# A change to a kernel

A Trainium2 kernel in raw Bass. Each change is traced through the code before it is run; then its result is given, and at the end why.

## The inputs

From the reference program:

~~~python
kernel_name = 'mk_flamingo_gated_d2_seqx_r4_02cdb5'
~~~

The reference program's inputs, by name, type and shape:

~~~text
x: float32 [16, 256, 256]
ctx_1024: float32 [16, 256, 256]
mask_B_ik0: int32 [16]
g_xattn: float32 [2]
g_ffn: float32 [2]
L0_xattn_Wq: float32 [256, 256]
L0_xattn_Wk: float32 [256, 256]
L0_xattn_Wv: float32 [256, 256]
L0_xattn_bv: float32 [256]
L0_xattn_Wo: float32 [256, 256]
L0_xattn_bo: float32 [256]
L0_ffn_gate_w: float32 [8, 256]
L0_ffn_up_w: float32 [8, 256, 256]
L0_ffn_up_b: float32 [8, 256]
L0_ffn_down_w: float32 [8, 256, 256]
L0_ffn_down_b: float32 [8, 256]
L0_ffn_sh_up_w: float32 [256, 256]
L0_ffn_sh_up_b: float32 [256]
L0_ffn_sh_down_w: float32 [256, 256]
L0_ffn_sh_down_b: float32 [256]
L1_xattn_W_q: float32 [256, 256]
L1_xattn_W_k: float32 [256, 256]
L1_xattn_W_v: float32 [256, 256]
L1_xattn_W_o: float32 [256, 256]
L1_ffn_Wp: float32 [256, 256]
L1_ffn_sim_matrix: float32 [8, 256]
L1_ffn_temperature: float32 []
L1_ffn_W1: float32 [8, 256, 1024]
L1_ffn_b1: float32 [8, 1024]
L1_ffn_W2: float32 [8, 1024, 256]
L1_ffn_b2: float32 [8, 256]
~~~

## The kernel

This version passes the check below. Parts that the changes do not touch are left out, as marked.

~~~python
# ... lines 1 to 4 stand in the diff
F32 = mybir.dt.float32
BF16 = mybir.dt.bfloat16
I32 = mybir.dt.int32
U32 = mybir.dt.uint32
ALU = mybir.AluOpType
ACT = mybir.ActivationFunctionType
AX_X = mybir.AxisListType.X
LN_EPS = 1e-5
CAUSAL_FILL = -1e30
NEG_HI, NEG_LO = -999424.0, -576.0
class Step:
    def __init__(self, pair, off, count):
        self.pair, self.off, self.count = pair, off, count
    def at(self, d):
        return self.pair * 2 + (self.off + d)
    def half(self, d):
        return self.pair + (self.off + d) // 2
    def par(self, d):
        return (self.off + d) % 2
    def has(self, d):
        return not isinstance(self.pair, int) or 0 <= self.at(d) < self.count
# ... lines 26 to 39 stand in the diff
    if isinstance(value, int) and value <= 0:
        return
    eng.wait_ge(sem, value + base)
def wait_apart(eng, sem, value, met, met_value):
    if not isinstance(value, int):
        value = eng.snap(value)
    eng.wait_ge(met, met_value)
    eng.wait_ge(sem, value)
class Resident:
    def __init__(self, nc, ctx, tokens, width):
        def sb(name, shape, dt):
            return ctx.enter_context(nc.sbuf_tensor(name, shape, dt))
        self.x = sb("x_rows", [P, tokens // P, width], F32)
# ... lines 53 to 56 left out
        self.y_sent = [[ctx.enter_context(nc.semaphore(f"y_sent{layer}{n}")) for n in range(2)] for layer in range(2)]
# ... lines 58 to 64 left out
def setup_phase(nc, keep, g_xattn, g_ffn):
    with ExitStack() as ctx:
# ... lines 67 to 88 left out
def attention_phase(nc, keep, layer, x_in, ctx_in, lens, weights, biases, scratch):
    B, S, D = ctx_in.shape
    H, HD = 16, D // 16
# ... lines 92 to 94 left out
    RUNS = (((0, 1, 2), 0), ((0, 1), 1), ((0,), 2))
    STACK = HD * sum(len(qs) for qs, _ in RUNS)
    MASK_ROWS = 0 if causal else 2
    MAX_ROW = STACK + MASK_ROWS
# ... lines 99 to 107 left out
    with ExitStack() as ctx:
        def sb(name, shape, dt=F32):
            return ctx.enter_context(nc.sbuf_tensor(tag + name, shape, dt))
        def pair(name, shape, dt=F32):
            return [sb(f"{name}{n}", shape, dt) for n in range(2)]
        def sem(name):
            s = ctx.enter_context(nc.semaphore(tag + name))
            all_sems.append(s)
            return s
# ... lines 117 to 121 left out
        ctx_rows = pair("ctx_rows", [P, TC, D])
        xn = pair("xn", [P, TC, D])
        xn_t = pair("xn_t", [P, KC, S])
        ctx_t = pair("ctx_t", [P, KC, S])
# ... lines 126 to 131 left out
        qk = pair("qk", [P, 2 * KC, S])
        rest = sb("rest", [P, 2 * KC, S])
        parts = pair("parts", [P, 2 * KC, 3, S], BF16)
        q_stack = pair("q_stack", [P, H, S], BF16)
        k_stack = pair("k_stack", [P, H, S], BF16)
        v_ones = pair("v_ones", [P, TC, H, VW])
# ... lines 138 to 140 left out
        max_t = pair("max_t", [3 * H, S], BF16)
# ... lines 142 to 148 left out
        heads_t = pair("heads_t", [P, GROUPS, S])
# ... lines 150 to 154 left out
        else:
            lens_i = sb("lens_i", [P, B], I32)
            lens_f = sb("lens_f", [P, B])
            iota_t = sb("iota_t", [P, S])
            neg_col = sb("neg_col", [P, 1])
            valid = sb("valid", [P, S])
            mask_row = pair("mask_row", [P, S], BF16)
        stage = [ctx.enter_context(nc.psum_tensor(f"{tag}stage{n}", [P, 512], F32)) for n in range(2)]
        scores = [ctx.enter_context(nc.psum_tensor(f"{tag}scores{n}", [P, 512], F32)) for n in range(2)]
        scores_t = [ctx.enter_context(nc.psum_tensor(f"{tag}scores_t{n}", [P, 512], F32)) for n in range(2)]
        pv = [ctx.enter_context(nc.psum_tensor(f"{tag}pv{n}", [P, 512], F32)) for n in range(2)]
        w_loaded = sem("w_loaded")
# ... lines 167 to 172 stand in the diff
        wo_cleared = sem("wo_cleared")
        wo_spread = sem("wo_spread")
        x_loaded = sems("x_loaded")
        ctx_loaded = sems("ctx_loaded")
        stats_done = sem("stats_done")
        mean_done = sem("mean_done")
        eps_added = sem("eps_added")
        rstd_done = sem("rstd_done")
# ... lines 181 to 211 left out
        mixed_ready = sem("mixed_ready")
        recip_done = sem("recip_done")
        recip_copied = sem("recip_copied")
        den_picked = sem("den_picked")
        recip_spread = sem("recip_spread")
        heads_t_ready = sem("heads_t_ready")
        o_done = sem("o_done")
        x_updated = sem("x_updated")
# ... lines 220 to 226 stand in the diff
        def _(sp):
            for n, w in enumerate(weights):
                sp.dma_start(w_rows[:, n], w.rearrange("(c p) d -> p c d", p=P)).then_inc(w_loaded, 16)
            if causal:
                bv, bo = biases
                for c in range(TC):
                    sp.dma_start(bv_rows[:, c], bv.rearrange("(a d) -> a d", a=1).to_broadcast((P, D))).then_inc(consts_loaded, 16)
                sp.dma_start(bo_rows[:], bo.rearrange("(a d) -> a d", a=1).to_broadcast((P, D))).then_inc(consts_loaded, 16)
# ... lines 235 to 239 left out
            sp.wait_ge(consts_ready, N_READY)
            def step(i):
                if i.has(5):
                    need(sp, stats_done, i.at(3) + 1)
                    sp.dma_start(keep.x[:, bass.ds(i.at(5) * TC, TC), :], x_tiles[i.at(5)]).then_inc(x_loaded[i.par(5)], 16)
                if i.has(4):
                    need(sp, ctx_turned, i.at(2) + 1)
                    sp.dma_start(ctx_rows[i.par(4)][:], ctx_tiles[i.at(4)]).then_inc(ctx_loaded[i.par(4)], 16)
                if i.has(2):
                    p = i.par(2)
                    need(sp, parts_ready, i.at(2) + 1)
                    sp.dma_start(scratch[p].rearrange("n j p s -> p (n j) s"), parts[p][:].rearrange("p n j s -> p (n j) s")).then_inc(parts_stored[p], 16)
                    need(sp, parts_stored[p], (i.half(2) + 1) * 16)
                    for half in range(2):
                        need(sp, scores_t_done, i.at(0) * H + HH * (half + 1))
                        hs = slice(half * HH, half * HH + HH)
                        row = 0
                        for qs, k in RUNS:
                            rows = slice(row, row + HD * len(qs))
                            row = rows.stop
                            q_src = scratch[p][half, qs[0]:qs[-1] + 1].rearrange("j (d h) s -> (j d) (h s)", d=HD)
                            k_src = scratch[p][KC + half, k:k + 1].rearrange("a (d h) s -> a d (h s)", d=HD)
                            sp.dma_start(q_stack[p][rows, hs, :].rearrange("r h s -> r (h s)"), q_src).then_inc(stacked[half][p], 16)
                            sp.dma_start(k_stack[p][rows, hs, :].rearrange("r h s -> r (h s)"),
                                         k_src.to_broadcast((len(qs), HD, HH * S))).then_inc(stacked[half][p], 16)
                        if not causal:
                            row = mask_row[p][STACK:STACK + 2, :].unsqueeze(1).to_broadcast((2, HH, S))
                            sp.dma_start(k_stack[p][STACK:STACK + 2, hs, :], row).then_inc(stacked[half][p], 16)
            pipeline(sp, step, B, FIRST, LAST, HEAD, TAIL)
# ... lines 269 to 274 stand in the diff
            pool.wait_ge(wo_cleared, 2)
            nc.gpsimd.affine_select(out=den_rows[:], in_=den_rows[:], compare_op=ALU.not_equal, fill=1.0,
                                    base=-HD, pattern=[[-VW, GH]], channel_multiplier=1).then_inc(wo_cleared, 1)
            nc.gpsimd.memset(minus_half[:], -0.5).then_inc(consts_step, 1)
            if causal:
                nc.gpsimd.memset(mask_st[:], 0.0).then_inc(consts_step, 1)
                nc.gpsimd.memset(mask_ts[:], 0.0).then_inc(consts_step, 1)
                pool.wait_ge(consts_step, 3)
                nc.gpsimd.affine_select(out=mask_st[:], in_=mask_st[:], compare_op=ALU.is_gt, fill=CAUSAL_FILL,
# ... lines 284 to 290 left out
            else:
# ... lines 292 to 295 left out
                nc.gpsimd.memset(neg_col[STACK:STACK + 1, :], NEG_HI).then_inc(consts_step, 1)
                pool.wait_ge(consts_step, 4)
            nc.gpsimd.memset(var_eps[:], 1.0).then_inc(consts_ready, 1)
            def rstd_of(b, base):
# ... lines 300 to 303 left out
                if causal:
# ... lines 305 to 307 left out
                    rows = keep.x[:, bass.ds(b * TC, TC), :] if not isinstance(b, int) else keep.x[:, b * TC:b * TC + TC, :]
                    nc.gpsimd.tensor_tensor(rows, rows, bo_rows[:].unsqueeze(1).to_broadcast((P, TC, D)), ALU.add).then_inc(x_biased, 1)
            rstd_of(0, 0)
            def step(i):
                if i.has(4):
                    rstd_of(i.at(4), 0)
            pipeline(pool, step, B, FIRST, LAST, HEAD, TAIL)
        @block.vector
# ... lines 316 to 322 stand in the diff
            if causal:
                nc.vector.tensor_scalar(bo_rows[:], bo_rows[:], keep.tanh_gates[:, gate_col:gate_col + 1], None, ALU.mult).then_inc(bo_gated, 1)
            else:
                nc.vector.tensor_copy(lens_f[:], lens_i[:]).then_inc(bo_gated, 1)
                dve.wait_ge(bo_gated, 1)
            def ln_stats(b, n, x_par):
                dve.wait_ge(x_loaded[x_par], (n + 1) * 16)
                for c in range(TC):
# ... lines 331 to 352 left out
            def evac_k(i):
# ... lines 354 to 358 left out
                else:
                    n = bass.ds(b, 1)
# ... lines 361 to 363 left out
                    nc.vector.tensor_scalar(mask_row[p][STACK:STACK + 2, :], iota_t[STACK:STACK + 2, :], lens_f[STACK:STACK + 2, n],
                                            neg_col[STACK:STACK + 2, :], ALU.is_ge, ALU.mult).then_inc(valid_done, 1)
# ... lines 366 to 369 left out
            def step(i):
# ... lines 371 to 384 left out
                def update_x():
# ... lines 386 to 389 left out
                    rows = keep.x[:, bass.ds(b * TC, TC), :].rearrange("p c d -> p (c d)")
# ... lines 391 to 445 left out
            pipeline(dve, step, B, FIRST, LAST, HEAD, TAIL)
        @block.scalar
        def _(act):
# ... lines 449 to 483 left out
            def step(i):
# ... lines 485 to 489 left out
                if i.has(0):
# ... lines 491 to 495 left out
                    for j in range(3):
                        act.dma_start(q_stack[p][MAX_ROW + j:MAX_ROW + j + 1, :, :],
# ... lines 498 to 522 left out
            pipeline(act, step, B, FIRST, LAST, HEAD, TAIL)
        @block.tensor
        def _(pe):
# ... lines 526 to 544 left out
            pe.wait_ge(consts_ready, N_READY)
# ... lines 546 to 579 left out
            def front(i):
# ... lines 581 to 588 left out
                if i.has(0):
                    wait_apart(pe, max_ready, i.at(0) + 1, consts_ready, N_READY)
# ... lines 591 to 629 left out
            def score_head(i, h):
# ... lines 631 to 634 left out
                bank, q, k = scores[h % 2], q_stack[p], k_stack[p]
                rows = slice(0, STACK + MASK_ROWS)
# ... lines 637 to 646 left out
            def score_head_t(i, h):
# ... lines 648 to 651 left out
                bank, q, k = scores_t[h % 2], q_stack[p], k_stack[p]
# ... lines 653 to 663 left out
            def mix_group(i, g):
# ... lines 665 to 671 left out
                for t in range(TC):
                    first, col = (t * P, t * S) if causal else (0, t * S)
                    for n in range(GH):
                        h = g * GH + n
                        last = nc.tensor.matmul(bank[n * VW:(n + 1) * VW, at + first:at + S], v_ones[p][:, t, h, :],
                                                probs[h % NP][:, col:col + S - first], start=(t == 0), stop=(t == TC - 1),
                                                tile_position=(0, n * VW))
                last.then_inc(pv_done, 1)
            def step(i):
                front(i)
                between = {}
                if i.has(-1):
                    between |= {2: project_heads}
                if i.has(1):
                    between |= {5: project_v}
                if i.has(3):
                    between |= {8: turn_xn, 10: turn_ctx}
                for h in range(H):
                    if i.has(1):
                        score_head(i, h)
                    if i.has(0):
                        score_head_t(i, h)
                        if h % GH == 1 and h > GH:
                            mix_group(i, h // GH - 1)
                    if h in between:
                        between[h](i)
                if i.has(0):
                    mix_group(i, GROUPS - 1)
            pipeline(pe, step, B, FIRST, LAST, HEAD, TAIL)
    clear_semaphores(nc, all_sems)
TS = 256
TT = TS // P
ROW = 258
EXPERTS = 8
def region_rows(tokens):
# ... lines 707 to 714 stand in the diff
        def sb(name, shape, dt=F32):
            return ctx.enter_context(nc.sbuf_tensor(tag + name, shape, dt))
        def sem(name):
# ... lines 718 to 725 stand in the diff
        self.up_bias = sb("up_bias", [P, EXPERTS * F // P])
        self.pad_rows = sb("pad_rows", [P, TT, ROW])
        self.pad_slot = sb("pad_slot", [P, EXPERTS, TT], U32)
        self.up = [sb(f"up{n}", [P, D // P, F]) for n in range(2)]
        self.down = [sb(f"down{n}", [P, F // P, D]) for n in range(2)]
        self.down_bias = sb("down_bias", [P, EXPERTS, D])
        self.w_loaded = [sem(f"w_loaded{n}") for n in range(2)]
        self.bias_loaded = sem("bias_loaded")
    def load_weights(self, eng, up_w, down_w, e, n):
        eng.dma_start(self.up[n][:], up_w[e].rearrange("(c p) f -> p c f", p=P)).then_inc(self.w_loaded[n], 16)
        eng.dma_start(self.down[n][:], down_w[e].rearrange("(c p) d -> p c d", p=P)).then_inc(self.w_loaded[n], 16)
def route_phase(nc, keep, routed, layer, F, up_w, up_b, down_w, down_b, gate, shared, xs, x_acc):
    NT = keep.x.shape[1]
    D = keep.x.shape[2]
    C, KC = 2, D // P
    S = C * P
    NB = NT // C
    tokens = NT * P
# ... lines 744 to 750 stand in the diff
    tag = f"r{layer}_"
    J = tokens // TS
    all_sems = []
    with ExitStack() as ctx:
        def sb(name, shape, dt=F32):
            return ctx.enter_context(nc.sbuf_tensor(tag + name, shape, dt))
        def sem(name):
            s = ctx.enter_context(nc.semaphore(tag + name))
            all_sems.append(s)
            return s
# ... lines 761 to 793 left out
        pad_rows = routed.pad_rows
        pad_offset = sb("pad_offset", [P, TT])
        pad_slot_f = sb("pad_slot_f", [P, E, TT])
        pad_slot = routed.pad_slot
        count = sb("count", [P, E])
# ... lines 799 to 801 left out
        ends = sb("ends", [P, E])
        tile_iota = sb("tile_iota", [P, tiles])
        past = sb("past", [P, tiles, E])
        past_tiles = sb("past_tiles", [P, tiles, E])
        region = sb("region", [P, tiles])
        first_tile = sb("first_tile", [P, tiles])
        in_region = sb("in_region", [P, tiles])
        row_f = sb("row_f", [P, tiles])
        group_f = sb("group_f", [P, tiles])
# ... lines 811 to 834 left out
        def bank(name):
            return ctx.enter_context(nc.psum_tensor(tag + name, [P, 512], F32))
# ... lines 837 to 844 left out
        consts_ready = sem("consts_ready")
# ... lines 846 to 886 left out
        acc_tiles = x_acc[0:tokens, :].rearrange("(n c p) d -> n p c d", c=C, p=P)
        N_LOADS = 6 if soft else 4
        FIRST, LAST, HEAD, TAIL = -3, NB - 1, 5, 4
# ... lines 890 to 892 left out
        def _(sp):
# ... lines 894 to 899 left out
                sp.dma_start(sh_up_b_rows[:], sh_up_b.rearrange("(c p) -> c p", p=P)).then_inc(w_loaded, 16)
                sp.dma_start(sh_down_bias[:], sh_down_b.rearrange("(a d) -> a d", a=1).to_broadcast((P, D))).then_inc(w_loaded, 16)
            else:
                wp, sim, temperature = gate
                sp.dma_start(wp_rows[:], wp.rearrange("(c p) d -> p c d", p=P)).then_inc(w_loaded, 16)
                sp.dma_start(sim_rows[:], sim).then_inc(w_loaded, 16)
                sp.dma_start(temp[:], temperature.rearrange("(a d) -> a d", a=1).to_broadcast((P, 1))).then_inc(w_loaded, 16)
            for e in range(2):
# ... lines 908 to 918 stand in the diff
                    sp.dma_start(acc_tiles[b], keep.x[:, bass.ds(b * C, C), :]).then_inc(x_stored, 16)
                n_stores += NB
            else:
                sp.dma_start(x_acc[0:tokens, :].rearrange("(n p) d -> p n d", p=P), keep.x[:]).then_inc(x_stored, 16)
                n_stores += 1
            sp.wait_ge(x_stored, n_stores * 16)
        @block.gpsimd
        def _(pool):
# ... lines 927 to 933 left out
            nc.gpsimd.iota(tile_iota[:], pattern=[[1, tiles]], base=0, channel_multiplier=0, allow_small_or_imprecise_dtypes=True)
            nc.gpsimd.iota(full_steps[:], pattern=[[TS, J]], base=0, channel_multiplier=0,
# ... lines 936 to 944 left out
            nc.gpsimd.iota(pad_rows[:, :, D + 1], pattern=[[P, TT]], base=tokens, channel_multiplier=1,
                           allow_small_or_imprecise_dtypes=True).then_inc(consts_step, 1)
            pool.wait_ge(consts_step, 6)
            nc.gpsimd.memset(rstd[:], 1.0).then_inc(consts_ready, 1)
# ... lines 949 to 959 left out
            def bias_x(b):
# ... lines 961 to 963 left out
                x_rows = keep.x[:, bass.ds(b * C, C), :]
                nc.gpsimd.tensor_tensor(x_rows, x_rows, sh_down_bias[:].unsqueeze(1).to_broadcast((P, C, D)), ALU.add).then_inc(x_biased, 1)
            def step(i):
                b, p = i.at(0), i.par(0)
                if i.has(3):
                    add_eps(i.at(3))
                    rstd_of(i.at(3))
                if i.has(0):
                    pool.wait_ge(rows_ready, b + 1)
                    pool.wait_ge(rows_copied, b + 1)
                if soft:
                    if i.has(2):
                        bias_x(i.at(2))
                elif i.has(1):
                    pool.wait_ge(ss_floored, i.at(1) + 1)
                    nc.gpsimd.tensor_tensor(proj_rnorm[:], proj_ss_min[:], minus_half[:], ALU.pow).then_inc(rnorm_done, 1)
                if i.has(0):
                    for k in range(2):
                        for c in range(C):
                            pool.indirect_dma_start(out=xs, out_offset=bass.IndirectOffsetOnAxis(ap=slot[p][:, k, c:c + 1], axis=0),
                                                    in_=rows[p][:, k, c, :], in_offset=None).then_inc(rows_sent[p], 16)
            pipeline(pool, step, NB, FIRST, LAST, HEAD, TAIL)
# ... lines 986 to 988 left out
        def _(dve):
            dve.wait_ge(consts_ready, 1)
# ... lines 991 to 1017 left out
            def step(i):
                b, p = i.at(0), i.par(0)
                if i.has(2):
                    ln_apply(i)
                if i.has(0):
                    dve.wait_ge(gate_done, b + 1)
                    if soft:
                        nc.vector.tensor_copy(scores[:], gated[p][0][:, 0:C * E].rearrange("p (c e) -> p c e", c=C)).then_inc(scores_ready, 1)
                    else:
                        dve.wait_ge(rnorm_done, b + 1)
                        for c in range(C):
                            last = nc.vector.tensor_scalar(scores[:, c, :], gated[p][c][:, D:D + E], proj_rnorm[:, c:c + 1], temp_recip[:, 0:1], ALU.mult, ALU.mult)
                        last.then_inc(scores_ready, 1)
                if i.has(3):
                    ln(i.at(3))
                if i.has(0):
                    choose(i)
                elif i.has(3):
                    dve.wait_ge(stats_done, i.at(3) + 1)
                    ln_mean(i.at(3))
                if not soft and i.has(1):
                    floor_ss(i.at(1))
                if i.has(0):
                    place_rows(i)
            def choose(i):
                b, p = i.at(0), i.par(0)
                wait_apart(dve, scores_ready, b + 1, consts_ready, 1)
# ... lines 1045 to 1047 left out
                wait_apart(dve, top_done, b + 1, consts_ready, 1)
# ... lines 1049 to 1088 left out
                nc.vector.tensor_copy(rows[p][:, :, :, D + 1], token_ids[:, bass.ds(b * C, C)].unsqueeze(1).to_broadcast((P, 2, C)))
            def place_rows(i):
# ... lines 1091 to 1103 left out
                if soft:
                    dve.wait_ge(sh_down_done, b + 1)
                    dve.wait_ge(x_biased, b + 1)
                    x_rows = keep.x[:, bass.ds(b * C, C), :].rearrange("p c d -> p (c d)")
                    nc.vector.scalar_tensor_tensor(out=x_rows, in0=sh_y[:], scalar=keep.tanh_gates[:, gate_col:gate_col + 1],
                                                   in1=x_rows, op0=ALU.mult, op1=ALU.add).then_inc(x_updated, 1)
            pipeline(dve, step, NB, FIRST, LAST, HEAD, TAIL)
# ... lines 1111 to 1115 left out
            dve.wait_ge(counted, NB)
            tail_step(nc.vector.tensor_tensor(pad_slot_f[:], next_row[:].unsqueeze(2).to_broadcast((P, E, TT)),
                                              pad_offset[:].unsqueeze(1).to_broadcast((P, E, TT)), ALU.add))
            nc.vector.tensor_copy(pad_slot[:], pad_slot_f[:])
            tail_step(nc.vector.tensor_tensor(count[:], next_row[:], region_start[:], ALU.subtract))
            tail_step(nc.vector.tensor_tensor(beyond[:], count[:].unsqueeze(2).to_broadcast((P, E, J)),
                                              full_steps[:].unsqueeze(1).to_broadcast((P, E, J)), ALU.is_gt))
            tail_step(nc.vector.reduce_sum(n_tiles[:], beyond[:], AX_X))
# ... lines 1124 to 1129 stand in the diff
            tail_step(nc.vector.tensor_tensor(past_tiles[:], past[:], n_tiles[:].unsqueeze(1).to_broadcast((P, tiles, E)), ALU.mult))
            tail_step(nc.vector.reduce_sum(first_tile[:], past_tiles[:], AX_X))
            tail_step(nc.vector.tensor_tensor(in_region[:], tile_iota[:], first_tile[:], ALU.subtract))
            tail_step(nc.vector.tensor_scalar(row_f[:], region[:], float(R), None, ALU.mult))
            tail_step(nc.vector.scalar_tensor_tensor(out=row_f[:], in0=in_region[:], scalar=float(TS), in1=row_f[:], op0=ALU.mult, op1=ALU.add))
            nc.vector.tensor_copy(routed.tile_row[:], row_f[:])
            tail_step(nc.vector.tensor_tensor(group_f[:], past[:, :, E - 1], in_region[:], ALU.mult))
            tail_step(nc.vector.tensor_tensor(group_f[:], group_f[:], region[:], ALU.add))
            nc.vector.tensor_copy(routed.tile_group[:, 0:1], group_f[:, 0:1])
            nc.vector.tensor_copy(routed.tile_group[:, 1:1 + tiles], group_f[:])
            nc.vector.tensor_scalar(routed.tile_group[:, 1 + tiles:2 + tiles], group_f[:, tiles - 1:tiles], 1.0, None, ALU.add)
            tail_step(nc.vector.tensor_scalar(region[:], region[:], float(E - 1), None, ALU.min))
            nc.vector.tensor_copy(routed.tile_expert[:, 0:1], region[:, 0:1])
            nc.vector.tensor_copy(routed.tile_expert[:, 1:1 + tiles], region[:])
        @block.scalar
        def _(act):
            act.wait_ge(prep_turned, 1)
            nc.scalar.activation(routed.up_bias[:], ranked[:, 0:E * FC], ACT.Copy).then_inc(prep_copied, 1)
# ... lines 1148 to 1161 left out
            def step(i):
                if i.has(0):
                    b, p = i.at(0), i.par(0)
                    act.wait_ge(xn_ready, b + 1)
                    need(act, rows_sent[p], i.half(0) * 16 * 2 * C)
                    nc.scalar.activation(rows[p][:, :, :, 0:D], xn[p][:].unsqueeze(1).to_broadcast((P, 2, C, D)), ACT.Copy).then_inc(rows_copied, 1)
                    act.wait_ge(below_done, b + 1)
                    nc.scalar.activation(exps[:], below_top[:], ACT.Exp).then_inc(exps_done, 1)
                if i.has(1):
                    b, p = i.at(1), i.par(1)
                    if soft:
                        act.wait_ge(sh_up_done, b + 1)
                        need(act, sh_down_done, b)
                        for fc in range(KC):
                            last = nc.scalar.activation(sh_hidden[:, fc, :], sh_h[:, fc * S:(fc + 1) * S], ACT.Silu, bias=sh_up_bias[:, fc:fc + 1])
                        last.then_inc(sh_hidden_ready, 1)
                    else:
                        act.wait_ge(gate_done, b + 1)
                        need(act, ss_floored, b)
                        for c in range(C):
                            last = nc.scalar.activation(proj_sq[:, c, :], gated[p][c][:, 0:D], ACT.Square, accum_out=proj_ss[:, c:c + 1])
                        last.then_inc(ss_done, 1)
                if i.has(2):
                    act.wait_ge(xn_turned, i.at(2) + 1)
                    nc.scalar.activation(xn_t[:].rearrange("p k s -> p (k s)"), turned[:], ACT.Copy).then_inc(xn_t_ready, 1)
            pipeline(act, step, NB, FIRST, LAST, HEAD, TAIL)
        @block.tensor
        def _(pe):
# ... lines 1190 to 1215 left out
            pe.wait_ge(consts_ready, 1)
# ... lines 1217 to 1261 left out
            def step(i):
                if soft and i.has(0):
                    shared_down(i)
                if i.has(1):
                    gate_block(i)
                if i.has(0):
                    rank(i)
                if i.has(2):
                    turn(i)
            pipeline(pe, step, NB, FIRST, LAST, HEAD, TAIL)
    clear_semaphores(nc, all_sems)
def expert_phase(nc, keep, routed, layer, F, act_func, up_w, down_w, xs, x_acc):
    D = keep.x.shape[2]
    tokens = keep.x.shape[1] * P
    E = EXPERTS
    KC, FC = D // P, F // P
    tiles = tile_count(tokens)
    tag = f"e{layer}_"
    PER_BANK = 512 // TS
    N_BANKS = max(1, FC // PER_BANK)
    all_sems = []
    with ExitStack() as ctx:
        def sb(name, shape, dt=F32):
            return ctx.enter_context(nc.sbuf_tensor(tag + name, shape, dt))
        def sem(name):
            s = ctx.enter_context(nc.semaphore(tag + name))
            all_sems.append(s)
            return s
        up, down, down_bias = routed.up, routed.down, routed.down_bias
        xs_rows = [sb(f"xs_rows{n}", [P, TT, ROW]) for n in range(2)]
        xs_t = [sb(f"xs_t{n}", [P, KC, TS]) for n in range(2)]
        hidden = sb("hidden", [P, FC, TS])
# ... lines 1294 to 1297 left out
        def bank(name):
            return ctx.enter_context(nc.psum_tensor(tag + name, [P, 512], F32))
# ... lines 1300 to 1302 left out
        bias_loaded, w_loaded = routed.bias_loaded, routed.w_loaded
        pads_sent = keep.pads_sent[layer]
        xs_loaded = [sem(f"xs_loaded{n}") for n in range(2)]
        xs_turned = sem("xs_turned")
        xs_t_ready = sem("xs_t_ready")
        up_done = sem("up_done")
        hidden_ready = sem("hidden_ready")
        y_done = sem("y_done")
        bias_added = sem("bias_added")
        y_ready = sem("y_ready")
# ... lines 1313 to 1324 stand in the diff
                if isinstance(t, int) and t < 4:
                    with sp.If(group_of(sp, t + 1) > group_of(sp, t)):
                        sp.wait_ge(pads_sent, 16 * E * TT)
                else:
                    sp.wait_ge(pads_sent, 16 * E * TT)
                row = sp.value_load(routed.tile_row[0:1, bass.ds(t, 1)], min_val=0, max_val=routed_rows(tokens) - TS)
                sp.dma_start(xs_rows[n][:], xs[bass.ds(row, TS), :].rearrange("(c p) w -> p c w", p=P)).then_inc(xs_loaded[n], 16)
            load_rows(0, 0)
            load_rows(1, 1)
            def step(i):
                t = i.at(0)
                if not (isinstance(t, int) and t == 0):
                    e = expert_of(sp, t)
                    before = expert_of(sp, t - 1)
                    with sp.If(e > before):
                        with sp.If(e < E - 1):
                            sp.wait_ge(y_done, t)
                            nxt = nc.s_assert_within(e + 1, 1, E - 1, skip_runtime_bounds_check_because="e < E - 1 here")
                            with sp.If(nxt % 2 == 0):
                                routed.load_weights(sp, up_w, down_w, nxt, 0)
                            with sp.Else():
                                routed.load_weights(sp, up_w, down_w, nxt, 1)
                if i.has(2):
# ... lines 1348 to 1354 stand in the diff
                for c in range(TT):
                    pool.indirect_dma_start(out=xs, out_offset=bass.IndirectOffsetOnAxis(ap=routed.pad_slot[:, e, c:c + 1], axis=0),
                                            in_=routed.pad_rows[:, c, :], in_offset=None).then_inc(pads_sent, 16)
            def step(i):
                t, p = i.at(0), i.par(0)
                group, before = group_of(pool, t), group_of(pool, t - 1)
                with pool.If(group > before):
                    need(pool, y_sent[1 - p], i.half(1) * SENT)
                    pool.wait_ge(y_ready, t + 1)
                with pool.Else():
                    pool.wait_ge(y_ready, t + 1)
# ... lines 1366 to 1374 stand in the diff
                dve.wait_ge(xs_turned, t + 1)
                nc.vector.tensor_copy(xs_t[n][:].rearrange("p k s -> p (k s)"), turned[:, 0:KC * TS]).then_inc(xs_t_ready, 1)
            turn_out(0, 0)
            dve.wait_ge(bias_loaded, 16)
            def step(i):
                t, p = i.at(0), i.par(0)
                e = expert_of(dve, t)
                if i.has(1):
                    turn_out(i.at(1), i.par(1))
                dve.wait_ge(xs_loaded[p], 16 * (i.half(0) + 1))
                need(dve, y_sent[p], i.half(0) * SENT)
                nc.vector.tensor_copy(weight[p][:], xs_rows[p][:, :, D])
                nc.vector.tensor_copy(token[p][:], xs_rows[p][:, :, D + 1]).then_inc(meta_ready, 1)
                dve.wait_ge(y_done, t + 1)
                nc.vector.tensor_tensor(y_biased[p][:], y_bank[:].rearrange("p (c d) -> p c d", c=TT),
                                        down_bias[:, bass.ds(e, 1), :].to_broadcast((P, TT, D)), ALU.add).then_inc(bias_added, 1)
                dve.wait_ge(bias_added, t + 1)
                dve.wait_ge(meta_ready, t + 1)
# ... lines 1393 to 1399 stand in the diff
                t = i.at(0)
                e = expert_of(act, t)
                for fc in range(FC):
                    if fc % PER_BANK == 0:
                        act.wait_ge(up_done, N_BANKS * t + fc // PER_BANK + 1)
# ... lines 1405 to 1411 stand in the diff
                pe.wait_ge(xs_loaded[n], 16 * (half + 1))
                for kc in range(KC):
                    for c in range(TT):
                        last = nc.tensor.transpose(turned[:, kc * TS + c * P:kc * TS + c * P + P], xs_rows[n][:, c, kc * P:(kc + 1) * P], keep.ident[:])
                last.then_inc(xs_turned, 1)
            turn(0, 0, 0)
            def step(i):
                t, p = i.at(0), i.par(0)
                e = expert_of(pe, t)
                def through(n):
                    pe.wait_ge(w_loaded[n], (e // 2 + 1) * 32)
                    pe.wait_ge(xs_t_ready, t + 1)
                    for fc in range(FC):
                        g, at = fc // PER_BANK, fc % PER_BANK * TS
                        for kc in range(KC):
                            last = nc.tensor.matmul(h_bank[g][:, at:at + TS], up[n][:, kc, fc * P:(fc + 1) * P], xs_t[p][:, kc, :],
                                                    start=(kc == 0), stop=(kc == KC - 1))
                        if fc % PER_BANK == PER_BANK - 1:
                            last.then_inc(up_done, 1)
                    if i.has(1):
                        turn(i.at(1), i.par(1), i.half(1))
                    for c in range(TT):
                        for fc in range(FC):
                            if c == 0:
                                pe.wait_ge(hidden_ready, FC * t + fc + 1)
                            if c == 0 and fc == 0:
                                need(pe, bias_added, t)
                            last = nc.tensor.matmul(y_bank[:, c * D:(c + 1) * D], hidden[:, fc, c * P:(c + 1) * P], down[n][:, fc, :],
                                                    start=(fc == 0), stop=(fc == FC - 1))
                    last.then_inc(y_done, 1)
                with pe.If(e % 2 == 0):
# ... lines 1443 to 1449 stand in the diff
    B, S, D = x.shape
    tokens = B * S
    F0 = p["L0_ffn_up_w"].shape[2]
    F1 = p["L1_ffn_W1"].shape[2]
    scratch = [nc.dram_tensor(f"parts_dram{n}", (2 * D // P, 3, P, S), BF16, kind="Internal").ap() for n in range(2)]
    xs = nc.dram_tensor("routed_rows_dram", (routed_rows(tokens), ROW), F32, kind="Internal").ap()
    x_mid = nc.dram_tensor("x_mid_dram", (tokens + TS, D), F32, kind="Internal").ap()
    with ExitStack() as ctx:
        keep = Resident(nc, ctx, tokens, D)
# ... lines 1459 to 1461 left out
        with ExitStack() as tables:
            up_w, up_b, down_w, down_b = (p[f"L0_ffn_{w}"] for w in ("up_w", "up_b", "down_w", "down_b"))
            routed = Routed(nc, tables, 0, tokens, D, F0)
            route_phase(nc, keep, routed, 0, F0, up_w, up_b, down_w, down_b, [p["L0_ffn_gate_w"]],
                        [p[f"L0_ffn_sh_{w}"] for w in ("up_w", "up_b", "down_w", "down_b")], xs, x_mid)
            expert_phase(nc, keep, routed, 0, F0, ACT.Silu, up_w, down_w, xs, x_mid)
        attention_phase(nc, keep, 1, x_mid[0:tokens, :].rearrange("(b s) d -> b s d", s=S), ctx_in, lens,
                        [p[f"L1_xattn_{w}"] for w in ("W_q", "W_k", "W_v", "W_o")], None, scratch)
        with ExitStack() as tables:
            up_w, up_b, down_w, down_b = (p[f"L1_ffn_{w}"] for w in ("W1", "b1", "W2", "b2"))
            routed = Routed(nc, tables, 1, tokens, D, F1)
            route_phase(nc, keep, routed, 1, F1, up_w, up_b, down_w, down_b,
                        [p["L1_ffn_Wp"], p["L1_ffn_sim_matrix"], p["L1_ffn_temperature"]], None, xs, out)
            expert_phase(nc, keep, routed, 1, F1, ACT.Gelu, up_w, down_w, xs, out)
# ... lines 1476 to 1480 left out
def kernel(**inputs):
    import numpy as _np
    import concourse.bacc as _bacc
    from concourse.bass_utils import run_bass_kernel_spmd as _run
# ... lines 1485 to 1491 left out
    B, S, D = inputs["x"].shape
    out = nc.dram_tensor("out_rows", (B * S + TS, D), F32, kind="ExternalOutput").ap()
# ... lines 1494 to 1496 left out
~~~

## The check

Each version is built for the chip and then run in the instruction-level simulator with its race detector on. The run must end, and the outputs must be finite and agree with the reference within bounds. A version can fail by a data race, a semaphore race, a deadlock, NaN or inf, wrong values, a read of memory that it has not written, or a refusal by the build. The simulator fills memory that was never written with NaN and refuses most reads of bytes that still belong to an earlier tile.

## Change 1, to the kernel above

~~~diff
--- before.py
+++ after.py
@@ -1,4 +1,4 @@
-from contextlib import ExitStack
+from contextlib import ExitStack, nullcontext
 import concourse.bass as bass
 from concourse import mybir
 P = 128
@@ -26,14 +26,15 @@
     def upto(self, d):
         n = self.at(d) + 1
         return min(n, self.count) if isinstance(n, int) else n
-def pipeline(eng, step, count, first, last, head, tail):
+def pipeline(eng, step, count, first, last, head, tail, while_below=None):
     for i in range(first, first + head):
         step(Step(0, i, count))
     lo, hi = first + head, last + 1 - tail
     assert lo % 2 == 0 and (hi - lo) % 2 == 0
     with eng.Fori(lo // 2, hi // 2) as pair:
-        step(Step(pair, 0, count))
-        step(Step(pair, 1, count))
+        with eng.If(pair * 2 < while_below) if while_below is not None else nullcontext():
+            step(Step(pair, 0, count))
+            step(Step(pair, 1, count))
     for i in range(hi, last + 1):
         step(Step(0, i, count))
 def need(eng, sem, value, base=0):
@@ -167,6 +168,7 @@
         w_turned = sem("w_turned")
         w_ready = sem("w_ready")
         consts_loaded = sem("consts_loaded")
+        ones_filled = sem("ones_filled")
         consts_step = sem("consts_step")
         consts_ready = sem("consts_ready")
         bo_gated = sem("bo_gated")
@@ -220,7 +222,7 @@
         x_tiles = x_in.rearrange("b (c p) d -> b p c d", p=P)
         ctx_tiles = ctx_in.rearrange("b (c p) d -> b p c d", p=P)
         N_CONSTS = 3 if causal else 1
-        N_READY = 7
+        N_READY = 5
         FIRST, LAST, HEAD, TAIL = -3, B, 5, 7
         block = ctx.enter_context(nc.Block())
         @block.sync
@@ -269,6 +271,9 @@
         STACK_DMAS = 2 * len(RUNS) + (0 if causal else 1)
         @block.gpsimd
         def _(pool):
+            for n in range(2):
+                nc.gpsimd.memset(q_stack[n][STACK:P, :, :], 1.0).then_inc(ones_filled, 1)
+            pool.wait_ge(ones_filled, 2)
             nc.gpsimd.memset(eps[:], LN_EPS)
             nc.gpsimd.memset(wo_rows[:], 0.0).then_inc(wo_cleared, 1)
             nc.gpsimd.memset(den_rows[:], 0.0).then_inc(wo_cleared, 1)
@@ -316,7 +321,6 @@
         def _(dve):
             for n in range(2):
                 nc.vector.memset(v_ones[n][:], 1.0).then_inc(consts_ready, 1)
-                nc.vector.memset(q_stack[n][STACK:P, :, :], 1.0).then_inc(consts_ready, 1)
                 nc.vector.memset(k_stack[n][STACK:P, :, :], 1.0).then_inc(consts_ready, 1)
             dve.wait_ge(consts_ready, N_READY)
             dve.wait_ge(consts_loaded, 16 * N_CONSTS)
@@ -707,8 +711,9 @@
     return tokens + TS
 def tile_count(tokens):
     return 2 * tokens // TS + EXPERTS
+SPARE_TILES = 3
 def routed_rows(tokens):
-    return EXPERTS * region_rows(tokens) + (EXPERTS + 1) * TS
+    return EXPERTS * region_rows(tokens) + SPARE_TILES * TS
 class Routed:
     def __init__(self, nc, ctx, layer, tokens, D, F):
         tag = f"t{layer}_"
@@ -718,8 +723,9 @@
             s = ctx.enter_context(nc.semaphore(tag + name))
             self.all_sems.append(s)
             return s
-        tiles = tile_count(tokens)
+        tiles = tile_count(tokens) + 2
         self.all_sems = []
+        self.used_tiles = sb("used_tiles", [P, 1], I32)
         self.tile_expert = sb("tile_expert", [P, 1 + tiles], I32)
         self.tile_group = sb("tile_group", [P, 2 + tiles], I32)
         self.tile_row = sb("tile_row", [P, tiles], I32)
@@ -744,7 +750,7 @@
     R = region_rows(tokens)
     E = EXPERTS
     FC = F // P
-    tiles = tile_count(tokens)
+    tiles = tile_count(tokens) + 2
     soft = layer == 0
     gate_col = 2 + layer
     GW = E if soft else D + E
@@ -908,11 +914,11 @@
                 routed.load_weights(sp, up_w, down_w, e, e)
             sp.dma_start(routed.down_bias[:], down_b.rearrange("(a e) d -> a e d", a=1).to_broadcast((P, E, D))).then_inc(routed.bias_loaded, 16)
             sp.wait_ge(consts_ready, 1)
-            for n in range(E + 1):
+            for n in range(SPARE_TILES):
                 at = E * R + n * TS
                 sp.dma_start(xs[at:at + TS, :].rearrange("(c p) w -> p c w", p=P), pad_rows[:]).then_inc(x_stored, 16)
             sp.dma_start(x_acc[tokens:tokens + TS, :].rearrange("(c p) d -> p c d", p=P), pad_rows[:, :, 0:D]).then_inc(x_stored, 16)
-            n_stores = E + 2
+            n_stores = SPARE_TILES + 1
             if soft:
                 with sp.Fori(0, NB) as b:
                     sp.wait_ge(x_updated, b + 1)
@@ -1124,6 +1130,7 @@
             tail_step(nc.vector.tensor_copy(ends[:, 0:1], n_tiles[:, 0:1]))
             for e in range(1, E):
                 tail_step(nc.vector.tensor_tensor(ends[:, e:e + 1], ends[:, e - 1:e], n_tiles[:, e:e + 1], ALU.add))
+            nc.vector.tensor_copy(routed.used_tiles[:], ends[:, E - 1:E])
             tail_step(nc.vector.tensor_tensor(past[:], tile_iota[:].unsqueeze(2).to_broadcast((P, tiles, E)),
                                               ends[:].unsqueeze(1).to_broadcast((P, tiles, E)), ALU.is_ge))
             tail_step(nc.vector.reduce_sum(region[:], past[:], AX_X))
@@ -1313,12 +1320,17 @@
         meta_ready = sem("meta_ready")
         y_sent = keep.y_sent[layer]
         SENT = 16 * TT
-        FIRST, LAST, HEAD, TAIL = 0, tiles - 1, 2, 2
+        FIRST, LAST, HEAD, TAIL = 0, tiles - 1, 2, 0
+        AHEAD = tiles + 2
         block = ctx.enter_context(nc.Block())
         def expert_of(eng, t):
             return eng.value_load(routed.tile_expert[0:1, bass.ds(t + 1, 1)], min_val=0, max_val=E - 1)
         def group_of(eng, t):
-            return eng.value_load(routed.tile_group[0:1, bass.ds(t + 1, 1)], min_val=0, max_val=E + tiles)
+            return eng.value_load(routed.tile_group[0:1, bass.ds(t + 1, 1)], min_val=0, max_val=E + AHEAD)
+        def used_tiles(eng):
+            return eng.value_load(routed.used_tiles[0:1, 0:1], min_val=2 * tokens // TS, max_val=tiles)
+        def used_pairs(used):
+            return (used + 1) // 2
         @block.sync
         def _(sp):
             def load_rows(t, n):
@@ -1348,7 +1360,8 @@
                     sp.wait_ge(meta_ready, t + 1)
                     sp.wait_ge(xs_turned, t + 1)
                     load_rows(i.at(2), i.par(0))
-            pipeline(sp, step, tiles, FIRST, LAST, HEAD, TAIL)
+            used = used_tiles(sp)
+            pipeline(sp, step, AHEAD, FIRST, LAST, HEAD, TAIL, while_below=used)
         @block.gpsimd
         def _(pool):
             for e in range(E):
@@ -1366,9 +1379,11 @@
                 for c in range(TT):
                     pool.indirect_dma_start(out=x_acc, out_offset=bass.IndirectOffsetOnAxis(ap=token[p][:, c:c + 1], axis=0),
                                             in_=y[p][:, c, :], in_offset=None, compute_op=ALU.add).then_inc(y_sent[p], 16)
-            pipeline(pool, step, tiles, FIRST, LAST, HEAD, TAIL)
+            used = used_tiles(pool)
+            pipeline(pool, step, AHEAD, FIRST, LAST, HEAD, TAIL, while_below=used)
             for n in range(2):
-                pool.wait_ge(y_sent[n], SENT * tiles // 2)
+                pool.wait_ge(xs_loaded[n], (used_pairs(used) + 1) * 16)
+                pool.wait_ge(y_sent[n], used_pairs(used) * SENT)
         @block.vector
         def _(dve):
             def turn_out(t, n):
@@ -1393,7 +1408,8 @@
                 for c in range(TT):
                     last = nc.vector.tensor_scalar(y[p][:, c, :], y_biased[p][:, c, :], weight[p][:, c:c + 1], None, ALU.mult)
                 last.then_inc(y_ready, 1)
-            pipeline(dve, step, tiles, FIRST, LAST, HEAD, TAIL)
+            used = used_tiles(dve)
+            pipeline(dve, step, AHEAD, FIRST, LAST, HEAD, TAIL, while_below=used)
         @block.scalar
         def _(act):
             def step(i):
@@ -1405,7 +1421,8 @@
                     g, at = fc // PER_BANK, fc % PER_BANK * TS
                     nc.scalar.activation(hidden[:, fc, :], h_bank[g][:, at:at + TS], act_func,
                                          bias=routed.up_bias[:, bass.ds(e * FC + fc, 1)]).then_inc(hidden_ready, 1)
-            pipeline(act, step, tiles, FIRST, LAST, HEAD, TAIL)
+            used = used_tiles(act)
+            pipeline(act, step, AHEAD, FIRST, LAST, HEAD, TAIL, while_below=used)
         @block.tensor
         def _(pe):
             def turn(t, n, half):
@@ -1443,7 +1460,8 @@
                     through(0)
                 with pe.Else():
                     through(1)
-            pipeline(pe, step, tiles, FIRST, LAST, HEAD, TAIL)
+            used = used_tiles(pe)
+            pipeline(pe, step, AHEAD, FIRST, LAST, HEAD, TAIL, while_below=used)
     clear_semaphores(nc, all_sems + routed.all_sems)
 def gated_flamingo(nc, p, out):
     x, ctx_in, lens = p["x"], p["ctx_1024"], p["mask_B_ik0"]
~~~

### Trace

1. Hunks in order.
- `nullcontext` is imported.
- `pipeline` gains `while_below`: the two steps of each pair sit under `eng.If(pair * 2 < while_below)`.
- Attention: new semaphore `ones_filled`, `N_READY` 7 to 5. The memset of `q_stack[n][STACK:P]` moves from Vector to GpSimd.
- `SPARE_TILES = 3`; `routed_rows` shrinks from E+1 spare tiles to 3.
- `Routed` and `route_phase` use `tile_count + 2`; new `used_tiles` [P,1] I32.
- Route stores 3 pad tiles, with `n_stores` 4 instead of E+2.
- A copy of `ends[:, E-1:E]` goes into `used_tiles`.
- Expert phase: TAIL 0, AHEAD = tiles + 2, every engine loads `used`, and the pool's final waits change.

2. Is the `consts_ready` count right? Vector gives two for `v_ones` and two for `k_stack`; `memset(var_eps[:], 1.0).then_inc(consts_ready, 1)` gives one. That makes 5, which equals N_READY. No printed line keeps a 7.

3. Who orders the moved memset before q_stack's readers and writers? GpSimd increments `ones_filled` twice and waits for 2 before anything else, so its later `consts_ready` increment follows completed memsets. SP waits `consts_ready` at N_READY before its stacking DMAs, and PE waits for it too. ScalarE's DMA into `q_stack[p][MAX_ROW + j...]` has its waits in lines 491 to 495, left out. Before, Vector's own order could have protected that DMA; Vector now runs `dve.wait_ge(consts_ready, N_READY)` ahead of all its work, so anything ScalarE derives from Vector's results still follows the memset. No printed line weakens that order.

4. Is the operand legal? STACK = 16*(3+2+1) = 96, so the write covers partitions 96 to 127 of an SBUF bf16 tensor. The Trainium skill's GPSIMD page lists memset among that engine's operations and forbids only PSUM. `ones_filled` is made by `sem`, so it enters `all_sems` and is cleared with the rest. The next pool operation touches `eps`, a different tensor.

5. Loop bounds. Let T be `tile_count` and U the used tiles. In the expert phase `tiles` is still T. FIRST 0, HEAD 2 and TAIL 0 give lo = 2, hi = T, and the last range is empty. The old hi was T-2 and passed the evenness assertion, so T is even. Head steps are 0 and 1; pair 1 runs steps 2 and 3 if 2 < U. The last pair run is ceil(U/2)-1, so the number of pairs, head included, is P2 = ceil(U/2). This equals `used_pairs` = (used+1)//2. The head is unconditional and needs U of at least 1; two choices per token give at least 2*tokens/256 tiles, which is also the `min_val` of `used_tiles`.

6. How far do loads go? Step t loads t+2; with a symbolic pair `has` is always true, so loads reach tile 2*P2+1. For U even these extra tiles are U and U+1; for U odd they are U, U+1 and U+2. A tile past the end has region E and in-region index 0, 1 or 2, hence row E*R + k*256 with k at most 2. Three spare tiles are stored at exactly these rows, and the maximum row E*R + 512 equals `routed_rows(tokens) - TS`. So no unwritten row is read and the bound on `row` holds.

7. Do the table indices fit? 2*tokens is a multiple of 256, so the sum of eight ceilings is at most T-1, an odd number. The last step is then T-1 and the last load T+1. `tile_row` has T+2 entries, index T+1 is the last one. `tile_expert` is read at t+1 for t up to T-1, inside 1+T+2. `tile_group` is inside 2+T+2, and spare groups E+k stay under E+AHEAD. All route temporaries carry the same `tiles`, iota included.

8. Is `used_tiles` written before it is read? The last `tail_step` on `ends` precedes the copy; Vector later executes further waited tail steps, then `tile_row` and `tile_expert` copies in the same unincremented style. The readers are in the next phase's block, after route's block has ended and `clear_semaphores` has run. `ends` is not written again in printed lines. The float counts are small integers, exact as I32.

9. Pad stores: three into `xs` plus one into `x_acc` is 4, matching `SPARE_TILES + 1`; the branch increments then follow, and `sp.wait_ge(x_stored, n_stores * 16)` counts them all.

10. Semaphores at the end of the expert loop. Per parity there is one initial load and one per step: P2+1 loads of 16, exactly `(used_pairs(used) + 1) * 16`. The load of tile 2*P2+1 has no PE or Vector consumer, so this pool wait is what completes it before `xs_rows` is released and `xs_loaded` is cleared. `y_sent[n]` gets SENT per step, P2 times, equal to the second wait. With U=17, P2=9: xs_loaded 160 per parity, y_sent 288 per parity.

11. Can an extra turn hang? PE in its last step turns tile 2*P2, waiting `xs_loaded[0]` at 16*(P2+1), which SP issues in step 2*P2-2 of the same last pair. That load needs `meta_ready` and `xs_turned` at t+1, from the same step's Vector work and the previous step's turn. Vector's matching `turn_out` waits `xs_turned` 2*P2+1, which PE delivers after its up matmuls, without needing that step's y. All engines skip the same later pairs, since each reads the same count. No cycle appears.

12. Weight loads and a spare step (U odd). `expert_of` yields E-1 for t=U; `e < E - 1` blocks another load, and PE waits for `w_loaded[1]` at 128, reached if expert 7's weights were loaded as before. That counting is not altered by the diff.

13. Accumulates. A spare tile's group exceeds its predecessor's, so pool waits `y_sent[1 - p]` before scattering into pad tokens; this keeps the page on DMA's warning about overlapping accumulates satisfied. The final tile is covered by the last `y_sent` waits before `x_mid` is read.

14. Builder matters: the expression `(used + 1) // 2` and one more `If` nesting are new; existing code already uses `//` and `%` on loaded values, nested `If` and expression waits. Nothing printed shows a refusal.

15. Weighing: no fault follows from the printed lines. The riskiest new access is the unconsumed load of tile 2*P2+1 into `xs_rows`; its rows are among the three stored spares, and `pool.wait_ge(xs_loaded[n], (used_pairs(used) + 1) * 16)` closes it. Residual doubt lies in expression support. The expectation is a pass.

Verdict before the run: it passes the check (chance of passing: 82 in 100).

### Result

The version passed the check.

## Why change 1 passed

A near version failed with a data race:

~~~text
RaceCondition: Serialization hazard (Pool instruction with Q7 core 0 writing SBUF partitions 96-111 then Pool instruction with Q7 core 6 writing SBUF partitions 96-111): the earlier instruction is Pool instruction #11 and engine Pool is only synchronized with Pool instructions through #9 when the current instruction issues; two Q7 cores both reading, or both writing, the same 16 SBUF partitions at the same time can corrupt data and hang the Pool engine (seen on trn2 hardware). Make the Pool engine wait for the earlier instruction's completion before it issues the current one.
Earlier instruction:
[cut]
~~~

From that version to this one:

~~~diff
--- before.py
+++ after.py
@@ -169,4 +169,5 @@
         w_ready = sem("w_ready")
         consts_loaded = sem("consts_loaded")
+        ones_filled = sem("ones_filled")
         consts_step = sem("consts_step")
         consts_ready = sem("consts_ready")
@@ -222,5 +223,5 @@
         ctx_tiles = ctx_in.rearrange("b (c p) d -> b p c d", p=P)
         N_CONSTS = 3 if causal else 1
-        N_READY = 7
+        N_READY = 5
         FIRST, LAST, HEAD, TAIL = -3, B, 5, 7
         block = ctx.enter_context(nc.Block())
@@ -272,5 +273,6 @@
         def _(pool):
             for n in range(2):
-                nc.gpsimd.memset(q_stack[n][STACK:P, :, :], 1.0).then_inc(consts_ready, 1)
+                nc.gpsimd.memset(q_stack[n][STACK:P, :, :], 1.0).then_inc(ones_filled, 1)
+            pool.wait_ge(ones_filled, 2)
             nc.gpsimd.memset(eps[:], LN_EPS)
             nc.gpsimd.memset(wo_rows[:], 0.0).then_inc(wo_cleared, 1)
@@ -1361,6 +1363,4 @@
             used = used_tiles(sp)
             pipeline(sp, step, AHEAD, FIRST, LAST, HEAD, TAIL, while_below=used)
-            for n in range(2):
-                sp.wait_ge(xs_loaded[n], (used_pairs(used) + 1) * 16)
         @block.gpsimd
         def _(pool):
@@ -1383,4 +1383,5 @@
             pipeline(pool, step, AHEAD, FIRST, LAST, HEAD, TAIL, while_below=used)
             for n in range(2):
+                pool.wait_ge(xs_loaded[n], (used_pairs(used) + 1) * 16)
                 pool.wait_ge(y_sent[n], used_pairs(used) * SENT)
         @block.vector
~~~

The place most easily broken is the start of the GpSimd block. `nc.gpsimd.memset(q_stack[n][STACK:P, :, :], 1.0)` begins at partition 96 (STACK is 16*6), so Q7 core 0 serves partitions 96-111. A Pool instruction whose operand starts at partition 0 and spans them serves those same partitions from core 6.

The near version showed this clash: core 0 writing 96-111, then core 6 writing 96-111, the earlier being Pool instruction #11 with Pool synchronized only through #9. The message does not name the tensors. The earlier is a `q_stack` memset: those start at partition 96, and the wait added right after them is the only new Pool wait near them in the version that passed. The later is likely one of the memsets of `eps`, `wo_rows` or `den_rows` just after.

The deciding rule is the message's: two Q7 cores must not write the same 16 partitions at the same time, whichever tensors they write. Program order on Pool does not prevent it; the GPSIMD page likewise says consecutive Pool instructions are no barrier between the cores.

In the near version the memsets incremented `consts_ready`, on which Pool did not wait before `eps`. Here they increment `ones_filled`, and `pool.wait_ge(ones_filled, 2)` holds Pool until both finish. N_READY drops from 7 to 5 because those two increments moved. The other lines that differ move the `xs_loaded` wait from SP to Pool at the end of the expert phase; they put no wait near these memsets. In the passing kernel the memset ran on Vector, so no Q7 core wrote those rows of `q_stack`.

On a chip. No chip run of this version is shown, and a pass in the simulator leaves that open.

The trace in hindsight. The forecast was right. Step 3 decided it by noting that GpSimd "waits for 2 before anything else", but it used that line to order readers of `q_stack`. Step 4 looked at the neighbour and dismissed it as "a different tensor"; that is true, yet the hazard goes by partitions, so the trace never stated the risk that the wait closes. One phrase of step 3 is false in the letter: Vector's wait on `consts_ready` follows its own memsets of `v_ones` and `k_stack`, so it is not ahead of all its work. The recounts hold: 5 for `consts_ready`, 160 and 288 for U=17, and last row E*R + 512. Step 3 left ScalarE's waits in omitted lines. The pass closes step 14's builder doubt.

To carry over. When a memset starting at a nonzero partition moves onto GpSimd, check whether neighbouring Pool instructions give the same 16 partitions to another Q7 core, even in a different tensor, and look for a Pool wait on the earlier one's completion between them.
